# A change to a kernel

A Trainium2 kernel in raw Bass. Each change is traced through the code before it is run; then its result is given, and at the end why.

## The inputs

From the reference program:

~~~python
kernel_name = 'mk_metaformer_d2_conv_nhwc512_r4_b62b75'
~~~

The reference program's inputs, by name, type and shape:

~~~text
x: float32 [2, 16, 64, 128]
L0_conv_pos_bias: float32 [8, 64, 7]
L0_conv_W_qkv: float32 [128, 384]
L0_conv_W_out: float32 [128, 128]
L0_ffn_gate_w: float32 [8, 128]
L0_ffn_gate_b: float32 [8]
L0_ffn_sw1: float32 [2, 512, 128]
L0_ffn_sb1: float32 [2, 512]
L0_ffn_sw2: float32 [2, 128, 512]
L0_ffn_sb2: float32 [2, 128]
L0_ffn_rw1: float32 [8, 512, 128]
L0_ffn_rb1: float32 [8, 512]
L0_ffn_rw2: float32 [8, 128, 512]
L0_ffn_rb2: float32 [8, 128]
L1_conv_mask: float32 [1, 16, 1, 64, 64]
L1_conv_Wq: float32 [128, 128]
L1_conv_bq: float32 [128]
L1_conv_Wk: float32 [128, 128]
L1_conv_bk: float32 [128]
L1_conv_Wv: float32 [128, 128]
L1_conv_bv: float32 [128]
L1_conv_Wp: float32 [128, 128]
L1_conv_bp: float32 [128]
L1_conv_pos_bias: float32 [8, 64, 64]
L1_ffn_gate_w: float32 [8, 128]
L1_ffn_base_w1: float32 [8, 256, 128]
L1_ffn_spline_w1: float32 [8, 256, 128, 8]
L1_ffn_scaler_w1: float32 [8, 256, 128]
L1_ffn_base_w2: float32 [8, 256, 128]
L1_ffn_spline_w2: float32 [8, 256, 128, 8]
L1_ffn_scaler_w2: float32 [8, 256, 128]
L1_ffn_base_w3: float32 [8, 128, 256]
L1_ffn_spline_w3: float32 [8, 128, 256, 8]
L1_ffn_scaler_w3: float32 [8, 128, 256]
~~~

## The kernel

This version passes the check below. Parts that the changes do not touch are left out, as marked.

~~~python
from contextlib import ExitStack
import concourse.bass as bass
import numpy as np
from concourse import mybir
F32 = mybir.dt.float32
U32 = mybir.dt.uint32
F32R = mybir.dt.float32r
I32 = mybir.dt.int32
ACT = mybir.ActivationFunctionType
ALU = mybir.AluOpType
X = mybir.AxisListType.X
P = 128
TOKENS = 2048
TILES = TOKENS // P
GROUP = 4
TURNS = TILES // GROUP
HEADS = 8
DK = 16
PAIRS = HEADS // 2
BLK = 64
# ... lines 21 to 23 left out
EXPERTS = 8
SHARED = 2
FF0 = 512
CH0 = FF0 // P
ROW0 = 2 * FF0 + CH0
FF1 = 256
CH1 = FF1 // P
BASES = 8
# ... lines 32 to 38 left out
CHOICES = 2
SLOT_TILES = CHOICES * TOKENS // P + EXPERTS - 1
SPARE = P
PAIRED = CHOICES * TILES
# ... lines 43 to 49 left out
C_HALF = C_HEAD + HEADS
# ... lines 51 to 60 left out
    def __init__(self, sem, per_turn, credit=0):
        self.sem, self.per_turn, self.credit = sem, per_turn, credit
# ... lines 63 to 67 left out
    def __init__(self, sem, times=1, unroll=2, before=2):
        self.sem, self.times, self.unroll = sem, times, unroll
# ... lines 70 to 72 left out
    def wait(self, eng, turn, n, part=None):
# ... lines 74 to 76 left out
    def __init__(self, eng, sem, turn=0, per_turn=0, done=0):
        self.eng, self.sem, self.turn, self.per_turn, self.done = eng, sem, turn, per_turn, done
    def after(self, ins):
        ins.then_inc(self.sem, 1)
        self.done += 1
        self.eng.wait_ge(self.sem, self.turn * self.per_turn + self.done if self.per_turn else self.done)
def layer_norm_stats(sb, sem, tag, x_sb, eps, stats=None, arrivals=None):
# ... lines 84 to 110 left out
def attention(nc, sem, tag, x_sb, consts, load, arrived, keys, bias_of, fill, w, eps, next_stats,
              x_stats=None, x_arrivals=None):
    V_BUFFERS = 8
    L_BUFFERS = 3
    ident = consts[:, C_ID:C_ID + P]
    bq, bk, bv, bp = w.get("bq"), w.get("bk"), w.get("bv"), w.get("bp")
    with ExitStack() as own:
        def sb(name, shape, dt=F32):
            return own.enter_context(nc.sbuf_tensor(f"{tag}_{name}", shape, dt))
        def two(name, shape):
            return [sb(f"{name}{i}", shape) for i in range(2)]
        def ps(name, shape):
            return own.enter_context(nc.psum_tensor(f"{tag}_{name}", shape, F32))
# ... lines 124 to 130 left out
        probs = [sb(f"probs{i}", [P, HEADS, keys]) for i in range(L_BUFFERS)]
# ... lines 132 to 164 left out
        mixed = sem("mixed")
# ... lines 166 to 168 left out
        added = sem("added")
        measured = sem("measured")
# ... lines 171 to 178 left out
        def after(eng, count, n):
            if n >= 0:
                eng.wait_ge(count, n + 1)
        with nc.Block() as block:
# ... lines 183 to 186 left out
            def _(eng):
# ... lines 188 to 215 left out
                def turn_probs(n):
                    after(eng, norm_p, n)
                    after(eng, probsT_ok, n - 1)
                    for hp in range(PAIRS):
                        mm = eng.transpose(ps_P[:, hp, :], weights[n % 2][:, 2 * hp:2 * hp + 2, :], ident)
                    mm.then_inc(probs_turned, 1)
                @stage
                def mix(n):
# ... lines 224 to 228 left out
                    for hp in range(PAIRS):
                        cols = slice(2 * DK * hp, 2 * DK * (hp + 1))
                        for b in range(2):
                            rows = slice(b * BLK, (b + 1) * BLK)
                            for r in range(2):
                                mm = eng.matmul(ps_Z[cols, b, 0, 0:BLK], v[n % V_BUFFERS][rows, r, cols],
# ... lines 235 to 343 left out
            def _(eng):
# ... lines 345 to 347 left out
                half = consts[:, C_HALF:C_HALF + 2]
# ... lines 349 to 384 left out
                def add_out(n):
# ... lines 386 to 388 left out
                    eng.tensor_tensor(x_sb[:, n, :], x_sb[:, n, :], ps_out, ALU.add).then_inc(added, 1)
                @stage
                def measure(n):
                    after(eng, added, n)
                    eng.sem_inc(gate, 1)
                    eng.bn_stats(next_stats[:, n, :], x_sb[:, n, :]).then_inc(measured, 1)
# ... lines 395 to 402 left out
                eng.wait_ge(measured, TILES)
class SplineWeights:
    FIRST = BASES * 2 * FF1
    BUFFERS = 3
    def __init__(self, sb, sem, d, w12_dram, w3_dram):
# ... lines 408 to 410 left out
        self.loaded = [sem(f"loaded{i}") for i in range(self.BUFFERS)]
        self.stored = [sem(f"stored{i}") for i in range(self.BUFFERS)]
        self.scaled = [sem(f"scaled{i}") for i in range(self.BUFFERS)]
        self.folded = [sem(f"folded{i}") for i in range(self.BUFFERS)]
    def load(self, eng, e):
        a = e % self.BUFFERS
        if e >= self.BUFFERS:
            eng.wait_ge(self.stored[a], 32 * (e // self.BUFFERS))
        eng.dma_start(self.raw[a][:, 0:self.FIRST], self.d["experts1"][e, :, 0:self.FIRST]).then_inc(self.loaded[a], 16)
        eng.dma_start(self.raw[a][:, self.FIRST:].rearrange("p (k c) -> p k c", k=CH1),
                      self.d["experts1"][e, :, W12:].rearrange("p (k c) -> p k c", k=CH1)[:, :, 0:BASES * P])\
           .then_inc(self.loaded[a], 16)
        eng.dma_start(self.scal[a][:, :], self.d["scalers1"][e, :, :]).then_inc(self.loaded[a], 16)
    def views(self, e):
        raw, scal = self.raw[e % self.BUFFERS], self.scal[e % self.BUFFERS]
        return (raw[:, 0:self.FIRST].rearrange("p (c o) -> p c o", c=BASES), scal[:, 0:SCAL12],
# ... lines 427 to 437 stand in the diff
        eng.tensor_tensor(first[:, 0:FOLDS, :], first[:, 0:FOLDS, :], first[:, FOLDS:, :], ALU.subtract)\
           .then_inc(self.folded[a], 1)
        eng.wait_ge(self.scaled[a], 2 * (e // self.BUFFERS) + 2)
        for k in range(CH1):
            eng.tensor_tensor(last[:, k, 0:FOLDS, :], last[:, k, 0:FOLDS, :], last[:, k, FOLDS:, :],
                              ALU.subtract).then_inc(self.folded[a], 1)
    def store(self, eng, e):
        a = e % self.BUFFERS
        eng.wait_ge(self.folded[a], (1 + CH1) * (e // self.BUFFERS + 1))
        rows = slice(e * P, (e + 1) * P)
        eng.dma_start(self.w12_dram[rows, :], self.raw[a][:, 0:self.FIRST]).then_inc(self.stored[a], 16)
        eng.dma_start(self.w3_dram[rows, :], self.raw[a][:, self.FIRST:]).then_inc(self.stored[a], 16)
    def all_stored(self, eng):
        for a in range(self.BUFFERS):
            eng.wait_ge(self.stored[a], 32 * len(range(a, EXPERTS, self.BUFFERS)))
def top_two(eng, chain, sb, scores, far, smaller_first, tag):
# ... lines 454 to 457 left out
    first = sb(f"{tag}_first", [P, TILES])
    others = sb(f"{tag}_others", wide)
    order = smaller_first.unsqueeze(1).to_broadcast(wide)
    for k in range(CHOICES):
# ... lines 462 to 468 left out
        chain.after(eng.tensor_tensor(choice[:, k, :, :], level[:, :, :], first[:, :].unsqueeze(2).to_broadcast(wide),
                                      ALU.is_equal))
    return choice, best
def gelu_experts(nc, ctx, x_sb, consts, d, splines, wt, gate, b2, pos1, mask1, s_w, s_small, lane_hot, window_bias,
                 normed_dram, routed_dram, own_sem, to_clear, stats):
    ident = consts[:, C_ID:C_ID + P]
    with ExitStack() as own:
        def sb(name, shape, dt=F32):
            return own.enter_context(nc.sbuf_tensor(f"f0_{name}", shape, dt))
        def ps(name, shape):
            return own.enter_context(nc.psum_tensor(f"f0_{name}", shape, F32))
        sem = own_sem
# ... lines 481 to 487 stand in the diff
        nT = sb("nT", [P, TILES, P])
        probs = sb("probs", wide)
        top = sb("top", [P, TILES])
        mix = sb("mix", [P, TILES, ALL])
        mixT = xn[0:ALL, :, :]
        hid = [sb(f"hid{i}", [P, CH0, GROUP * P]) for i in range(2)]
        chosen = sb("chosen", wide)
        smaller_first = sb("smaller_first", [P, EXPERTS])
        goes_on = sb("goes_on", [P, EXPERTS, TILES])
        picked = sb("picked", [P, CHOICES, TILES, EXPERTS])
        base = sb("base", wide)
        total = sb("total", [P, EXPERTS, TILES])
        upto = sb("upto", [P, EXPERTS, TILES])
        many = sb("many", [P, EXPERTS, TILES])
# ... lines 502 to 508 stand in the diff
        slot_i = sb("slot_i", [P, CHOICES, TILES], I32)
# ... lines 510 to 524 stand in the diff
        ps_dn = [ps(f"ps_dn{i}", [P, GROUP, P]) for i in range(3)]
        ps_t = ps("ps_t", [P, GROUP, P])
# ... lines 527 to 538 stand in the diff
        gated = sem("gated")
        s_shift = sem("s_shift")
        s_exp = sem("s_exp")
        chosen_ok = sem("chosen_ok")
        counted = sem("counted")
        mixed = sem("mixed")
# ... lines 545 to 549 left out
        tokens_ok = sem("tokens_ok")
        up = sem("up")
        acted = sem("acted")
        down = sem("down")
        added = sem("added")
# ... lines 555 to 561 stand in the diff
        h_summed = sem("h_summed")
        h_ok = sem("h_ok")
        y_summed = sem("y_summed")
        y_ok = sem("y_ok")
# ... lines 566 to 573 stand in the diff
                for s in to_clear:
                    eng.sem_clear(s)
                eng.wait_ge(normed, TILES)
                eng.dma_start(normed_dram[0:TOKENS, :].rearrange("(t p) c -> p t c", p=P), xn[:, :, :]).then_inc(kept, 16)
                eng.dma_start(normed_dram[TOKENS:, :], xn[:, 0, :]).then_inc(kept, 16)
                def lot(n):
                    return eng.value_load(lots[0:1, n:n + 1], min_val=SHARED, max_val=ALL - 1)
                def fetch(n):
                    if n >= SLOT_TILES:
                        return
                    b = n % W_BUFFERS
                    now = lot(n)
                    if n < W_BUFFERS:
                        eng.dma_start(wr[b][:, :], d["experts0"][bass.ds(now, 1), :, :]).then_inc(in_w[b], 16)
                        return
                    eng.wait_ge(y_summed, n - W_BUFFERS + 1)
                    with eng.If(now != lot(n - W_BUFFERS)):
# ... lines 591 to 610 stand in the diff
                for g in range(TURNS + 1):
                    if g >= 1:
                        eng.wait_ge(turned_out, g)
                    if g < TURNS:
                        for t in range(GROUP):
                            eng.wait_ge(normed, g * GROUP + t + 1)
                            mm = eng.transpose(turning[g % 2][:, t, :], xn[:, g * GROUP + t, :], ident)
                        mm.then_inc(turned, 1)
                    if g >= 1:
                        for t in range((g - 1) * GROUP, g * GROUP):
                            mm = eng.matmul(ps_g[:, t, :], nT[:, t, :], gate[:, 0:EXPERTS], start=True, stop=True)
                mm.then_inc(gated, 1)
                def go_up(s):
                    a, g = divmod(s, TURNS)
                    eng.wait_ge(s_w[a], 16)
                    for c in range(CH0):
                        i = s * CH0 + c
                        if i >= 3:
                            eng.wait_ge(acted, i + 1 - 3)
                        eng.matmul(ps_up[i % 3][:, :], wt[a][:, c * P:(c + 1) * P],
                                   nT[:, g * GROUP:(g + 1) * GROUP, :], start=True, stop=True).then_inc(up, 1)
                def go_down(s):
                    a, g = divmod(s, TURNS)
                    eng.wait_ge(acted, (s + 1) * CH0)
                    if s >= 3:
                        eng.wait_ge(added, s - 2)
                    if a == 1:
                        eng.wait_ge(mixT_out, g + 1)
                    for t in range(GROUP):
                        for c in range(CH0):
                            mm = eng.matmul(ps_dn[s % 3][:, t, :], hid[s % 2][:, c, t * P:(t + 1) * P],
                                            wt[a][:, FF0 + c * P:FF0 + (c + 1) * P],
                                            start=(c == 0), stop=(c == CH0 - 1 and a == 0))
                        if a == 1:
                            mm = eng.matmul(ps_dn[s % 3][:, t, :], mixT[:, g * GROUP + t, :], b2[:, :],
                                            start=False, stop=True)
                    mm.then_inc(down, 1)
                def turn_mix(g):
                    eng.wait_ge(mixed, 1)
                    if g >= 1:
                        eng.wait_ge(mixT_out, g)
                    for t in range(GROUP):
                        mm = eng.transpose(ps_t[0:ALL, t, :], mix[:, g * GROUP + t, :], ident)
                    mm.then_inc(mixT_mm, 1)
                def count():
                    eng.wait_ge(chosen_ok, 1)
                    eng.matmul(ps_before, consts[:, C_UPPER:C_UPPER + P], chosen[:, :, :], start=True, stop=True)
                    eng.matmul(ps_total, consts[:, C_ONES:C_ONES + P], chosen[:, :, :], start=True, stop=True)\
                       .then_inc(counted, 1)
                def list_slots():
# ... lines 661 to 677 stand in the diff
                        if n >= 2:
                            eng.wait_ge(x_copied, n - 1)
                        eng.transpose(ps_xT[n % 2], slot_x[n % X_BUFFERS][:, :], ident).then_inc(x_turned, 1)
                def slot_up(n):
                    if n < SLOT_TILES:
                        b = n % W_BUFFERS
                        eng.wait_ge(in_w[b], 16 * (n // W_BUFFERS + 1))
                        eng.wait_ge(x_copied, n + 1)
                        if n >= 2:
                            eng.wait_ge(h_ok, n - 1)
                        for c in range(CH0):
                            mm = eng.matmul(ps_h[n % 2][:, c, :], wr[b][:, c * P:(c + 1) * P], slot_xT[n % 2][:, :],
                                            start=True, stop=True)
                        mm.then_inc(h_summed, 1)
                def slot_down(n):
                    if n >= 0:
                        eng.wait_ge(h_ok, n + 1)
                        if n >= 2:
                            eng.wait_ge(y_ok, n - 1)
                        for c in range(CH0):
                            mm = eng.matmul(ps_y[n % 2], slot_h[n % 2][:, c, :],
# ... lines 699 to 721 stand in the diff
                for g in range(TURNS):
                    eng.wait_ge(turned, g + 1)
                    eng.activation(nT[:, g * GROUP:(g + 1) * GROUP, :], turning[g % 2][:, :, :], ACT.Copy)\
                       .then_inc(turned_out, 1)
                eng.wait_ge(s_shift, 1)
                eng.activation(probs[:, :, :], probs[:, :, :], ACT.Exp).then_inc(s_exp, 1)
                eng.preload_act_table(ACT.Gelu)
                def gelus(s):
                    a = s // TURNS
                    if s >= 2:
                        eng.wait_ge(down, s - 1)
                    for c in range(CH0):
                        i = s * CH0 + c
                        eng.wait_ge(up, i + 1)
                        eng.activation(hid[s % 2][:, c, :], ps_up[i % 3][:, :], ACT.Gelu,
                                       bias=wt[a][:, 2 * FF0 + c:2 * FF0 + c + 1]).then_inc(acted, 1)
                def copy_mix(g):
# ... lines 739 to 746 stand in the diff
                        if n >= 2:
                            eng.wait_ge(h_summed, n - 1)
                        eng.activation(slot_xT[n % 2][:, :], ps_xT[n % 2], ACT.Copy).then_inc(x_copied, 1)
                def slot_gelu(n):
                    if n < SLOT_TILES:
                        b = n % W_BUFFERS
                        eng.wait_ge(h_summed, n + 1)
                        if n >= 2:
                            eng.wait_ge(y_summed, n - 1)
                        for c in range(CH0):
                            ins = eng.activation(slot_h[n % 2][:, c, :], ps_h[n % 2][:, c, :], ACT.Gelu,
                                                 bias=wr[b][:, 2 * FF0 + c:2 * FF0 + c + 1])
                        ins.then_inc(h_ok, 1)
                def copy_y(n):
                    if n >= 0:
                        b = n % Y_BUFFERS
                        eng.wait_ge(y_summed, n + 1)
                        if n >= Y_BUFFERS:
                            eng.wait_ge(out_y[b], 16 * (n // Y_BUFFERS))
                        eng.activation(slot_y[b][:, :], ps_y[n % 2], ACT.Copy).then_inc(y_ok, 1)
                for n in range(2):
                    copy_x(n)
                for n in range(SLOT_TILES + 1):
                    slot_gelu(n)
                    copy_x(n + 2)
                    copy_y(n - 1)
                    if n in STORE:
# ... lines 774 to 782 stand in the diff
                    if n < SLOT_TILES:
                        if n >= X_BUFFERS:
                            eng.wait_ge(x_turned, n - X_BUFFERS + 1)
                        eng.sem_inc(gate_sem, 1)
# ... lines 787 to 807 stand in the diff
                starts = consts[:, C_TILE:C_TILE + SLOT_TILES]
                eng.memset(mix[:, :, 0:SHARED], 1.0)
                eng.memset(goes_on[:, :, 0:1], 0.0)
                eng.memset(goes_on[:, :, 1:], 1.0)
                eng.tensor_scalar(smaller_first[:, :], starts[:, 0:EXPERTS], -1.0, float(EXPERTS * P), ALU.mult, ALU.add)
                stats_vector(eng)
                for t in range(TILES):
                    eng.tensor_scalar(xn[:, t, :], x_sb[:, t, :], moments[:, t, 0:1], rstd[:, t:t + 1],
                                      ALU.subtract, ALU.mult).then_inc(normed, 1)
                splines.prepare(eng, 0)
                eng.wait_ge(gated, 1)
                chain.after(eng.tensor_tensor(probs[:, :, :], ps_g,
                                              gate[:, EXPERTS:].unsqueeze(1).to_broadcast(wide), ALU.add))
# ... lines 821 to 826 stand in the diff
                chain.after(eng.tensor_tensor(probs[:, :, :], probs[:, :, :],
                                              top[:, :].unsqueeze(2).to_broadcast(wide), ALU.mult))
                choice, weight = top_two(eng, chain, sb, probs[:, :, :], -4.0, smaller_first[:, :], "route")
                eng.tensor_tensor(chosen[:, :, :], choice[:, 0, :, :], choice[:, 1, :, :], ALU.add).then_inc(chosen_ok, 1)
                def add_shared(s):
                    eng.wait_ge(down, s + 1)
                    if s >= 1:
                        eng.wait_ge(added, s)
                    g = s % TURNS
# ... lines 836 to 841 stand in the diff
                flat = "p a b -> p (a b)"
                chain.after(eng.tensor_tensor_scan(upto[:, :, :].rearrange(flat), goes_on[:, :, :].rearrange(flat),
                                                   total[:, :, :].rearrange(flat), 0.0, ALU.mult, ALU.add))
# ... lines 845 to 849 left out
                chain.after(eng.tensor_tensor(
                    before[:, :, :], tiles_of[:, :].unsqueeze(1).to_broadcast(shape),
                    consts[:, C_EARLIER:C_TILE].rearrange("p (a b) -> p a b", b=EXPERTS), ALU.mult))
# ... lines 853 to 860 left out
                pairs = [P, CHOICES, TILES, EXPERTS]
                chain.after(eng.tensor_tensor(picked[:, :, :, :], choice[:, :, :, :],
                                              base[:, :, :].unsqueeze(1).to_broadcast(pairs), ALU.mult))
                chain.after(eng.tensor_reduce(slot[:, :, :], picked[:, :, :, :], X, ALU.add))
                chain.after(eng.tensor_copy(slot_i[:, :, :], slot[:, :, :]))
                chain.after(eng.tensor_scalar(slot_i[:, :, :], slot_i[:, :, :], P - 1, None, ALU.bitwise_and))
                chain.after(eng.tensor_scalar(lane[:, :, :], slot_i[:, :, :], -float(P), None, ALU.add))
                chain.after(eng.scalar_tensor_tensor(begins[:, :, :], slot[:, :, :], -float(P), lane[:, :, :],
                                                     ALU.add, ALU.subtract))
                shape = [P, CHOICES, TILES, SLOT_TILES + 1]
# ... lines 871 to 878 stand in the diff
                                      ALU.is_equal).then_inc(hot, 1)
                shape = [P, SLOT_TILES, EXPERTS]
                chain.after(eng.tensor_tensor(begun[:, :, :], start[:, :].unsqueeze(1).to_broadcast(shape),
                                              starts.unsqueeze(2).to_broadcast(shape), ALU.is_le))
# ... lines 883 to 897 stand in the diff
                                            pos1[:, :, :].unsqueeze(2).to_broadcast(shape),
                                            mask1[:, 2 * n:2 * n + 2, :].unsqueeze(1).to_broadcast(shape), ALU.add)
# ... lines 900 to 922 stand in the diff
def route(sb, sem, x_sb, consts, d, normed_dram, out, tokens, shares, lots, stats, ps_turns, ps_lists, ps_slots,
          ps_shares):
    AT_ONCE = 8
# ... lines 926 to 928 left out
    moments, rstd, stats_vector, stats_scalar = layer_norm_stats(sb, sem, "ln", x_sb, 1e-5, stats)
# ... lines 930 to 935 left out
    chosen = sb("rt_chosen", wide)
# ... lines 937 to 942 left out
    before = sb("rt_before", [P, EXPERTS, EXPERTS])
    start = sb("rt_start", [P, EXPERTS])
    begun = sb("rt_begun", [P, SLOT_TILES, EXPERTS])
# ... lines 946 to 949 left out
    slot = sb("rt_slot", [P, CHOICES, TILES])
# ... lines 951 to 953 left out
    in_tile = sb("rt_in_tile", [P, CHOICES, TILES, SLOT_TILES + 1])
    entry = sb("rt_entry", [P, CHOICES, TILES, SLOT_TILES + 1], F32R)
    share_entry = sb("rt_share_entry", [P, CHOICES, TILES, 2, SLOT_TILES + 1], F32R)
    lane_off = sb("rt_lane_off", [P, PAIRED - BY_VECTOR, P])
    lane_hot = sb("rt_lane_hot", [P, CHOICES * TILES, P], F32R)
    share_high = sb("rt_share_high", [P, CHOICES, TILES], F32R)
    share_rest = sb("rt_share_rest", [P, CHOICES, TILES])
    empty = sb("rt_empty", [P, SLOT_TILES])
# ... lines 962 to 969 left out
    chosen_ok = sem("rt_chosen_ok")
# ... lines 971 to 979 left out
    kept = sem("rt_kept")
    begun_out = sem("rt_begun_out")
    lots_ok = sem("rt_lots_ok")
    tokens_ok = sem("rt_tokens_ok")
# ... lines 984 to 992 left out
    def tensor(eng):
        eng.wait_ge(s_gate, 16)
        for g in range(TURNS + 1):
            if g >= 1:
                eng.wait_ge(turned_out, g)
            if g < TURNS:
                for t in range(GROUP):
                    eng.wait_ge(normed, g * GROUP + t + 1)
                    mm = eng.transpose(ps_turns[g % 2][:, t, :], xn[:, g * GROUP + t, :], ident)
                mm.then_inc(turned, 1)
            if g >= 1:
                for t in range((g - 1) * GROUP, g * GROUP):
                    mm = eng.matmul(ps_g[:, t, :], nT[:, t, :], gate[:, :], start=True, stop=True)
# ... lines 1006 to 1010 left out
        order = [*range(BY_VECTOR, PAIRED), *range(BY_VECTOR)]
        for i in order:
# ... lines 1013 to 1017 left out
            mm = eng.matmul(ps_slots[:, :], lane_hot[:, i, :], entry[:, k, t, :],
                            start=(i == order[0]), stop=(i == order[-1]))
        mm.then_inc(listed, 1)
    def tensor_shares(eng):
        eng.wait_ge(entered, 2)
        for i in range(PAIRED):
            k, t = divmod(i, TILES)
            mm = eng.matmul(ps_shares[:, :, :], lane_hot[:, i, :], share_entry[:, k, t, :, :],
# ... lines 1026 to 1046 left out
    def vector(eng):
        chain = Chain(eng, s_chain)
# ... lines 1049 to 1111 left out
        found = ps_slots[:, 0:SLOT_TILES]
# ... lines 1113 to 1128 left out
        chain = Chain(eng, shares_ok)
# ... lines 1130 to 1139 left out
def spline_experts(nc, ctx, x_sb, consts, ident, normed_dram, out, d, splines, slots, lots, stats, cleared):
    with ExitStack() as own:
        def sb(name, shape, dt=F32):
            return own.enter_context(nc.sbuf_tensor(f"kan_{name}", shape, dt))
        def ps(name, shape):
            return own.enter_context(nc.psum_tensor(f"kan_{name}", shape, F32))
        def sem(name):
            return cleared.pop() if cleared else ctx.enter_context(nc.semaphore(f"kan_{name}"))
# ... lines 1148 to 1183 left out
        ps_lists = ps("ps_lists", [P, GROUP * P])
        ps_slots = ps("ps_slots", [P, 3, SLOT_TILES + 1])
        in_x, in_12, in_3 = pair("in_x"), pair("in_12", 2), pair("in_3", 2)
        tokens_x = [sb(f"tokens_x{i}", [P, 1], U32) for i in range(2)]
        slots_y = [sb(f"slots_y{i}", [P, 2], U32) for i in range(2)]
        tokens_ok = count("tokens_ok")
        slots_ok = count("slots_ok")
        scattered = TileCount(sem("scattered"), 16, before=0)
        out_y = count("out_y")
# ... lines 1193 to 1195 left out
        y_ok = count("y_ok")
# ... lines 1197 to 1216 left out
        with nc.Block() as block:
# ... lines 1218 to 1224 left out
                    def fetch():
                        eng.dma_start(buffer, prepared(table[bass.ds(now, P), :])).then_inc(arrived.of(n), 16)
                        eng.dma_start(base_buffer, base_table(base[bass.ds(now, P), :])).then_inc(arrived.of(n), 16)
# ... lines 1228 to 1263 left out
            def _(eng):
# ... lines 1265 to 1284 left out
                def layer3(turn, n):
                    if exists(turn, n):
# ... lines 1287 to 1290 left out
                        for i in range(CH1 * FEAT):
# ... lines 1292 to 1294 left out
                            mm = eng.matmul(ps_y[n % 2][:, :], lhs, w3[n % 2][:, i * P:(i + 1) * P],
# ... lines 1296 to 1311 left out
            def _(eng):
# ... lines 1313 to 1354 left out
                def half(turn, n):
# ... lines 1356 to 1358 left out
                def store(turn, n):
                    if exists(turn, n):
                        ph.used.wait(eng, turn, n)
                        out_y.wait(eng, turn, n - 2)
                        slots_ok.wait(eng, turn, n)
                        eng.activation(y_sb[n % 2][:, :], ps_y[n % 2][:, :], ACT.Copy, scale=slots_y[n % 2][:, 1:2].bitcast(F32))\
                           .then_inc(y_ok.sem, 1)
# ... lines 1366 to 1442 left out
            def _(eng):
                for c in (tokens_ok, slots_ok, out_y):
                    c.give_credit(eng)
                def gather_x(turn, n):
                    if exists(turn, n):
                        px.turned.wait(eng, turn, n - 2)
                        eng.sem_inc(gate, 1)
                        if isinstance(turn, int):
                            at = 2 * turn + n
                            eng.sem_inc(tokens_ok.sem, 1)
                            token = slots[:, 0, at:at + 1]
                        else:
                            token = tokens_x[n % 2][:, 0:1]
# ... lines 1456 to 1458 left out
                        eng.indirect_dma_start(out=slot_x[n % 2][:, :], out_offset=None, in_=normed_dram,
                                               in_offset=bass.IndirectOffsetOnAxis(ap=token, axis=0))\
# ... lines 1461 to 1465 left out
                def landed_y(turn, n):
                    if exists(turn, n):
                        scattered.wait(eng, turn, n)
                        eng.sem_inc(out_y.sem, 1)
                def scatter_y(turn, n):
                    if exists(turn, n):
                        y_ok.wait(eng, turn, n)
                        slots_ok.wait(eng, turn, n)
                        eng.sem_inc(gate, 1)
                        eng.indirect_dma_start(
                            out=out, out_offset=bass.IndirectOffsetOnAxis(ap=slots_y[n % 2][:, 0:1], axis=0),
                            in_=y_sb[n % 2][:, :], in_offset=None, compute_op=ALU.add).then_inc(scattered.sem, 16)
                eng.wait_ge(kept, 32)
# ... lines 1479 to 1494 left out
def build(nc, d, out, stop=9):
    with ExitStack() as ctx:
        def sb(name, shape, dt=F32):
            return ctx.enter_context(nc.sbuf_tensor(name, shape, dt))
        def sem(name):
            return ctx.enter_context(nc.semaphore(name))
        x_sb = sb("x_sb", [P, TILES, P])
# ... lines 1502 to 1505 left out
        s_x = [sem(f"s_x{g}") for g in range(TURNS)]
        s_c = sem("s_c")
        s_w0 = sem("s_w0")
        attention_sems = {}
        gelu_sems = []
        def gelu_sem(name):
            s = sem(f"f0_{name}")
            if not name.startswith(("in_x", "in_back")):
                gelu_sems.append(s)
            return s
        def attention_sem(name):
            if name not in attention_sems:
                attention_sems[name] = sem(f"att_{name}")
            return attention_sems[name]
# ... lines 1520 to 1526 stand in the diff
        slots = sb("slots", [P, 2, SLOT_TILES], U32)
        lots = sb("lots", [P, SLOT_TILES], U32)
        prepared = ctx.enter_context(ExitStack())
        splines = SplineWeights(lambda name, shape: prepared.enter_context(nc.sbuf_tensor(f"sw_{name}", shape, F32)),
                                lambda name: sem(f"sw_{name}"), d, w12_dram, w3_dram)
        with ExitStack() as early:
            def early_sb(name, shape):
                return early.enter_context(nc.sbuf_tensor(name, shape, F32))
            wt = [early_sb(f"wt{i}", [P, ROW0]) for i in range(SHARED)]
# ... lines 1536 to 1539 left out
            s_w = [sem(f"s_wt{i}") for i in range(SHARED)]
            s_small = sem("s_small")
            with ExitStack() as own:
# ... lines 1543 to 1545 left out
                def load0(eng):
                    for g in range(TURNS):
                        at = slice(g * GROUP, (g + 1) * GROUP)
# ... lines 1549 to 1569 left out
                attention(nc, attention_sem, "a0", x_sb, consts, load0, arrived0, BLK + 2 * NEIGH,
# ... lines 1571 to 1615 left out
def layouts(i):
# ... lines 1617 to 1624 left out
    rows = keys.reshape(PAIRS, 2 * BLK, -1).transpose(1, 0, 2)
    rows = np.repeat(rows, 2, 1)
# ... lines 1627 to 1665 left out
~~~

## The check

Each version is built for the chip and then run in the instruction-level simulator with its race detector on. The run must end, and the outputs must be finite and agree with the reference within bounds. A version can fail by a data race, a semaphore race, a deadlock, NaN or inf, wrong values, a read of memory that it has not written, or a refusal by the build. The simulator fills memory that was never written with NaN and refuses most reads of bytes that still belong to an earlier tile.

## Change 1, to the kernel above

~~~diff
--- before.py
+++ after.py
@@ -427,11 +427,17 @@
                 raw[:, self.FIRST:].rearrange("p (k c o) -> p k c o", k=CH1, c=BASES),
                 scal[:, SCAL12:].rearrange("p (k o) -> p k o", k=CH1))
     def prepare(self, eng, e):
+        self.begin(eng, e)
+        self.finish(eng, e)
+    def begin(self, eng, e):
         a = e % self.BUFFERS
         first, scal12, last, scal3 = self.views(e)
         eng.wait_ge(self.loaded[a], 48 * (e // self.BUFFERS + 1))
         eng.tensor_tensor(first, first, scal12.unsqueeze(1).to_broadcast([P, BASES, 2 * FF1]), ALU.mult)\
            .then_inc(self.scaled[a], 1)
+    def finish(self, eng, e):
+        a = e % self.BUFFERS
+        first, scal12, last, scal3 = self.views(e)
         eng.tensor_tensor(last, last, scal3.unsqueeze(2).to_broadcast([P, CH1, BASES, P]), ALU.mult)\
            .then_inc(self.scaled[a], 1)
         eng.wait_ge(self.scaled[a], 2 * (e // self.BUFFERS) + 1)
@@ -481,7 +487,7 @@
         ALL = EXPERTS + SHARED
         X_BUFFERS = 6
         W_BUFFERS = 4
-        Y_BUFFERS = 3
+        Y_BUFFERS = 4
         wide = [P, TILES, EXPERTS]
         moments, rstd, stats_vector, stats_scalar = layer_norm_stats(sb, sem, "ln", x_sb, 1e-5, stats)
         xn = sb("xn", [P, TILES, P])
@@ -502,7 +508,6 @@
         tiles_of = sb("tiles_of", [P, EXPERTS])
         before = sb("before", [P, EXPERTS, EXPERTS])
         start = sb("start", [P, EXPERTS])
-        begun = sb("begun", [P, SLOT_TILES, EXPERTS])
         owner = sb("owner", [P, SLOT_TILES])
         lots = sb("lots", [P, SLOT_TILES], U32)
         slot = sb("slot", [P, CHOICES, TILES])
@@ -510,15 +515,17 @@
         lane = sb("lane", [P, CHOICES, TILES])
         begins = sb("begins", [P, CHOICES, TILES])
         in_tile = sb("in_tile", [P, CHOICES, TILES, SLOT_TILES + 1])
-        entry = sb("entry", [P, CHOICES, TILES, SLOT_TILES + 1], F32R)
+        entry = sb("entry", [P, CHOICES, TILES, 2, SLOT_TILES + 1], F32R)
         empty = sb("empty", [P, SLOT_TILES])
-        rows = sb("rows", [P, CHOICES, TILES], U32)
+        second = sb("second", [P, SLOT_TILES])
+        token = sb("token", [P, SLOT_TILES])
         tokens = sb("tokens", [P, SLOT_TILES], U32)
+        rows = sb("rows", [P, SLOT_TILES], U32)
         slot_x = [sb(f"slot_x{i}", [P, P]) for i in range(X_BUFFERS)]
         slot_xT = [sb(f"slot_xT{i}", [P, P]) for i in range(2)]
         wr = [sb(f"wr{i}", [P, ROW0]) for i in range(W_BUFFERS)]
-        back = [wr[m // (ROW0 // P)][:, m % (ROW0 // P) * P:(m % (ROW0 // P) + 1) * P] for m in range(PAIRED)]
-        BACK = 8
+        begun = wr[0][:, 0:SLOT_TILES * EXPERTS].rearrange("p (n e) -> p n e", e=EXPERTS)
+        back = [wr[g][:, 0:CHOICES * GROUP * P].rearrange("p (k t c) -> p k t c", k=CHOICES, c=P) for g in range(TURNS)]
         slot_h = [sb(f"slot_h{i}", [P, CH0, P]) for i in range(2)]
         slot_y = [sb(f"slot_y{i}", [P, P]) for i in range(Y_BUFFERS)]
         ps_up = [ps(f"ps_up{i}", [P, GROUP * P]) for i in range(3)]
@@ -527,12 +534,13 @@
         ps_lists = ps("ps_lists", [P, GROUP * P])
         ps_g, ps_before, ps_total = (ps_lists[:, i * P:(i + 1) * P].rearrange("p (t e) -> p t e", e=EXPERTS)
                                      for i in range(3))
-        ps_slots = ps_lists[:, 3 * P:3 * P + SLOT_TILES + 1]
+        ps_slots = ps_lists[:, 3 * P:3 * P + 2 * (SLOT_TILES + 1)].rearrange("p (a n) -> p a n", a=2)
         turning = [ps_t, ps_dn[0]]
         ps_xT = [ps_t[:, 0, :], ps_lists[:, 0:P]]
         ps_h = [p[:, :].rearrange("p (a b) -> p a b", a=CH0) for p in ps_up[0:2]]
         ps_y = [ps_dn[i][:, 0, :] for i in range(2)]
         STEPS = SHARED * TURNS
+        LISTED = TURNS + 1
         normed = sem("normed")
         turned = sem("turned")
         turned_out = sem("turned_out")
@@ -555,7 +563,7 @@
         kept = sem("kept")
         in_x = [sem(f"in_x{i}") for i in range(X_BUFFERS)]
         in_w = [sem(f"in_w{i}") for i in range(W_BUFFERS)]
-        in_back = [sem(f"in_back{i}") for i in range(PAIRED // BACK)]
+        back_in = [sem(f"back_in{i}") for i in range(TURNS)]
         out_y = [sem(f"out_y{i}") for i in range(Y_BUFFERS)]
         x_turned = sem("x_turned")
         x_copied = sem("x_copied")
@@ -566,8 +574,8 @@
         measured = sem("measured")
         s_chain = sem("chain")
         gate_sem = sem("gate")
-        STORE = {5: 1, 10: 2, 15: 3, 20: 4, 25: 5, 33: 6}
-        LOAD = {10: 4, 15: 5, 20: 6, 25: 7}
+        STORE = {2: 3, 7: 4, 14: 5, 20: 6, 27: 7}
+        LOAD = {2: 5, 7: 6, 12: 7}
         with nc.Block() as block:
             @block.sync
             def _(eng):
@@ -591,20 +599,20 @@
                         eng.dma_start(wr[b][:, :], d["experts0"][bass.ds(now, 1), :, :]).then_inc(in_w[b], 16)
                     with eng.Else():
                         eng.sem_inc(in_w[b], 16)
-                def store(n):
-                    if n >= 0:
-                        eng.wait_ge(y_ok, n + 1)
-                        eng.dma_start(routed_dram[n * P:(n + 1) * P, :], slot_y[n % Y_BUFFERS][:, :])\
-                           .then_inc(out_y[n % Y_BUFFERS], 16)
                 splines.store(eng, 0)
                 splines.load(eng, 3)
+                splines.store(eng, 1)
+                splines.load(eng, 4)
                 eng.wait_ge(lots_ok, 1)
-                for n in range(W_BUFFERS):
+                for n in range(SLOT_TILES + W_BUFFERS):
                     fetch(n)
-                for n in range(SLOT_TILES):
-                    fetch(n + W_BUFFERS)
-                    store(n)
-                splines.store(eng, EXPERTS - 1)
+                for b in range(Y_BUFFERS):
+                    eng.wait_ge(out_y[b], 16 * len(range(b, SLOT_TILES, Y_BUFFERS)))
+                of_choices = routed_dram[0:CHOICES * TOKENS, :].rearrange("(k t p) c -> p k t c", k=CHOICES, p=P)
+                for g in range(TURNS):
+                    for k in range(CHOICES):
+                        eng.dma_start(back[g][:, k, :, :], of_choices[:, k, g * GROUP:(g + 1) * GROUP, :])\
+                           .then_inc(back_in[g], 16)
             @block.tensor
             def _(eng):
                 eng.wait_ge(s_small, 64)
@@ -661,17 +669,20 @@
                     for i in range(PAIRED):
                         k, t = divmod(i, TILES)
                         eng.wait_ge(hot, i + 1)
-                        mm = eng.matmul(ps_slots, lane_hot[:, k, t, :], entry[:, k, t, :],
+                        mm = eng.matmul(ps_slots, lane_hot[:, k, t, :], entry[:, k, t, :, :],
                                         start=(i == 0), stop=(i == PAIRED - 1))
                     mm.then_inc(listed, 1)
-                for s in range(TURNS):
-                    go_up(s)
+                for s in range(STEPS + 1):
+                    if s < STEPS:
+                        go_up(s)
+                    if TURNS <= s < STEPS:
+                        turn_mix(s - TURNS)
                     if s >= 1:
                         go_down(s - 1)
-                    if s == 2:
+                    if s == 1:
                         count()
-                go_down(TURNS - 1)
-                list_slots()
+                    if s == LISTED:
+                        list_slots()
                 def turn_x(n):
                     if n < SLOT_TILES:
                         eng.wait_ge(in_x[n % X_BUFFERS], 16 * (n // X_BUFFERS + 1))
@@ -699,23 +710,13 @@
                                             wr[n % W_BUFFERS][:, FF0 + c * P:FF0 + (c + 1) * P],
                                             start=(c == 0), stop=(c == CH0 - 1))
                         mm.then_inc(y_summed, 1)
-                eng.wait_ge(acted, TURNS * CH0)
                 for n in range(2):
                     turn_x(n)
-                eng.wait_ge(added, TURNS)
+                eng.wait_ge(added, STEPS)
                 for n in range(SLOT_TILES + 1):
                     slot_up(n)
                     turn_x(n + 2)
                     slot_down(n - 1)
-                eng.wait_ge(h_ok, SLOT_TILES)
-                for s in range(TURNS, STEPS + 1):
-                    if s < STEPS:
-                        go_up(s)
-                        turn_mix(s - TURNS)
-                    if s == TURNS:
-                        eng.wait_ge(y_ok, SLOT_TILES)
-                    else:
-                        go_down(s - 1)
             @block.scalar
             def _(eng):
                 stats_scalar(eng)
@@ -739,8 +740,13 @@
                     eng.wait_ge(mixT_mm, g + 1)
                     eng.activation(mixT[:, g * GROUP:(g + 1) * GROUP, :], ps_t[0:ALL, :, :], ACT.Copy)\
                        .then_inc(mixT_out, 1)
-                for s in range(TURNS):
+                for s in range(STEPS):
                     gelus(s)
+                    if s == TURNS:
+                        eng.wait_ge(kept, 32)
+                    if s >= TURNS:
+                        copy_mix(s - TURNS)
+                splines.store(eng, 2)
                 def copy_x(n):
                     if n < SLOT_TILES:
                         eng.wait_ge(x_turned, n + 1)
@@ -774,9 +780,6 @@
                         splines.store(eng, STORE[n])
                     if n in LOAD:
                         splines.load(eng, LOAD[n])
-                for s in range(TURNS, STEPS):
-                    gelus(s)
-                    copy_mix(s - TURNS)
             @block.gpsimd
             def _(eng):
                 def gather(n):
@@ -787,21 +790,21 @@
                         eng.indirect_dma_start(out=slot_x[n % X_BUFFERS][:, :], out_offset=None, in_=normed_dram,
                                                in_offset=bass.IndirectOffsetOnAxis(ap=tokens[:, n:n + 1], axis=0))\
                            .then_inc(in_x[n % X_BUFFERS], 16)
-                def gather_back(m):
-                    t, k = divmod(m, CHOICES)
-                    eng.indirect_dma_start(out=back[m], out_offset=None, in_=routed_dram,
-                                           in_offset=bass.IndirectOffsetOnAxis(ap=rows[:, k, t:t + 1], axis=0))\
-                       .then_inc(in_back[m // BACK], 16)
+                def scatter(n):
+                    if n >= 0:
+                        eng.wait_ge(y_ok, n + 1)
+                        eng.sem_inc(gate_sem, 1)
+                        eng.indirect_dma_start(
+                            out=routed_dram, out_offset=bass.IndirectOffsetOnAxis(ap=rows[:, n:n + 1], axis=0),
+                            in_=slot_y[n % Y_BUFFERS][:, :], in_offset=None).then_inc(out_y[n % Y_BUFFERS], 16)
                 eng.wait_ge(kept, 32)
                 eng.wait_ge(tokens_ok, 1)
-                for n in range(SLOT_TILES):
+                for n in range(X_BUFFERS - 1):
                     gather(n)
                 eng.wait_ge(tokens_ok, 2)
-                eng.wait_ge(y_summed, SLOT_TILES)
-                for b in range(Y_BUFFERS):
-                    eng.wait_ge(out_y[b], 16 * len(range(b, SLOT_TILES, Y_BUFFERS)))
-                for m in range(PAIRED):
-                    gather_back(m)
+                for n in range(SLOT_TILES):
+                    gather(n + X_BUFFERS - 1)
+                    scatter(n)
             @block.vector
             def _(eng):
                 chain = Chain(eng, s_chain)
@@ -821,6 +824,7 @@
                 chain.after(eng.tensor_reduce(top[:, :], probs[:, :, :], X, ALU.max))
                 eng.tensor_tensor(probs[:, :, :], probs[:, :, :], top[:, :].unsqueeze(2).to_broadcast(wide),
                                   ALU.subtract).then_inc(s_shift, 1)
+                splines.begin(eng, 1)
                 eng.wait_ge(s_exp, 1)
                 chain.after(eng.tensor_reduce(top[:, :], probs[:, :, :], X, ALU.add))
                 chain.after(eng.reciprocal(top[:, :], top[:, :]))
@@ -836,6 +840,9 @@
                     at = slice(g * GROUP, (g + 1) * GROUP)
                     eng.tensor_tensor(x_sb[:, at, :], x_sb[:, at, :], ps_dn[s % 3][:, :, :], ALU.add)\
                        .then_inc(added, 1)
+                eng.wait_ge(chosen_ok, 1)
+                eng.tensor_tensor(mix[:, :, SHARED:], chosen[:, :, :], probs[:, :, :], ALU.mult).then_inc(mixed, 1)
+                splines.finish(eng, 1)
                 add_shared(0)
                 eng.wait_ge(counted, 1)
                 chain.after(eng.tensor_copy(total[:, :, :], ps_total.rearrange("p t e -> p e t")))
@@ -871,8 +878,11 @@
                 chain.after(eng.tensor_tensor(in_tile[:, :, :, :], begins[:, :, :].unsqueeze(3).to_broadcast(shape),
                                               consts[:, C_TILE:C_TILE + SLOT_TILES + 1].unsqueeze(1).unsqueeze(1)
                                               .to_broadcast(shape), ALU.is_equal))
-                chain.after(eng.tensor_tensor(entry[:, :, :, :], in_tile[:, :, :, :],
+                eng.tensor_scalar(entry[:, 0, :, 1, :], in_tile[:, 0, :, :], 0.0, None, ALU.mult)
+                eng.tensor_copy(entry[:, 1, :, 1, :], in_tile[:, 1, :, :])
+                chain.after(eng.tensor_tensor(entry[:, :, :, 0, :], in_tile[:, :, :, :],
                                               consts[:, C_TOKEN:C_SPARE].unsqueeze(1).unsqueeze(3).to_broadcast(shape), ALU.mult))
+                add_shared(1)
                 for i in range(PAIRED):
                     k, t = divmod(i, TILES)
                     eng.tensor_scalar(lane_hot[:, k, t, :], consts[:, C_ROW:C_TOKEN], lane[:, k, t:t + 1], None,
@@ -883,15 +893,23 @@
                 chain.after(eng.tensor_reduce(owner[:, :], begun[:, :, :], X, ALU.add))
                 eng.tensor_scalar(lots[:, :], owner[:, :], float(SHARED - 1), None, ALU.add).then_inc(lots_ok, 1)
                 eng.wait_ge(listed, 1)
-                found = ps_slots[:, 0:SLOT_TILES]
+                found, choice_of = ps_slots[:, 0, 0:SLOT_TILES], ps_slots[:, 1, 0:SLOT_TILES]
                 chain.after(eng.tensor_scalar(empty[:, :], found, 0.0, consts[:, C_SPARE:C_END], ALU.is_equal, ALU.mult))
-                eng.scalar_tensor_tensor(tokens[:, :], found, -1.0, empty[:, :], ALU.add, ALU.add).then_inc(tokens_ok, 1)
-                for s in range(1, TURNS):
-                    add_shared(s)
-                eng.tensor_copy(rows[:, :, :], slot[:, :, :]).then_inc(tokens_ok, 1)
-                eng.tensor_tensor(mix[:, :, SHARED:], chosen[:, :, :], probs[:, :, :], ALU.mult).then_inc(mixed, 1)
-                for e in range(1, 4):
-                    splines.prepare(eng, e)
+                chain.after(eng.scalar_tensor_tensor(token[:, :], found, -1.0, empty[:, :], ALU.add, ALU.add))
+                eng.tensor_copy(tokens[:, :], token[:, :]).then_inc(tokens_ok, 1)
+                chain.after(eng.tensor_scalar(second[:, :], found, 0.0, None, ALU.is_equal))
+                chain.after(eng.tensor_tensor(second[:, :], second[:, :], choice_of, ALU.add))
+                eng.scalar_tensor_tensor(rows[:, :], second[:, :], float(TOKENS), token[:, :], ALU.mult, ALU.add)\
+                   .then_inc(tokens_ok, 1)
+                add_shared(2)
+                add_shared(3)
+                splines.prepare(eng, 2)
+                add_shared(4)
+                add_shared(5)
+                splines.begin(eng, 3)
+                add_shared(6)
+                splines.finish(eng, 3)
+                add_shared(7)
                 shape = [P, PAIRS, 2, BLK]
                 for n in range(WINDOWS // 2):
                     ins = eng.tensor_tensor(window_bias[:, n, :, :].rearrange("p (h b) k -> p h b k", b=2),
@@ -900,23 +918,23 @@
                 chain.after(ins)
                 for e in range(4, EXPERTS):
                     splines.prepare(eng, e)
-                def add_routed(j):
-                    eng.wait_ge(in_back[j], 16 * BACK)
-                    for m in range(j * BACK, (j + 1) * BACK):
-                        t, k = divmod(m, CHOICES)
-                        if k >= 1:
-                            eng.wait_ge(measured, m)
-                        xt = x_sb[:, t, :]
-                        eng.scalar_tensor_tensor(xt, back[m], weight[:, k, t:t + 1], xt, ALU.mult, ALU.add)\
-                           .then_inc(measured, 1)
+                eng.wait_ge(added, STEPS)
+                def add_routed(g):
+                    eng.wait_ge(back_in[g], 16 * CHOICES)
+                    for t in range(GROUP):
+                        for k in range(CHOICES):
+                            if k >= 1:
+                                eng.wait_ge(measured, CHOICES * (g * GROUP + t) + 1)
+                            at = g * GROUP + t
+                            xt = x_sb[:, at, :]
+                            eng.scalar_tensor_tensor(xt, back[g][:, k, t, :], weight[:, k, at:at + 1], xt,
+                                                     ALU.mult, ALU.add).then_inc(measured, 1)
                 def measure(g):
                     eng.wait_ge(measured, CHOICES * GROUP * (g + 1))
                     for t in range(g * GROUP, (g + 1) * GROUP):
                         ins = eng.bn_stats(stats[:, t, :], x_sb[:, t, :])
                     return ins
                 for g in range(TURNS):
-                    add_shared(TURNS + g)
-                    eng.wait_ge(added, TURNS + g + 1)
                     add_routed(g)
                     ins = measure(g)
                 chain.after(ins)
@@ -1520,7 +1538,7 @@
         w12_dram = nc.dram_tensor("w12_dram", (EXPERTS * P, SplineWeights.FIRST), F32).ap()
         w3_dram = nc.dram_tensor("w3_dram", (EXPERTS * P, CH1 * BASES * P), F32).ap()
         normed_dram = nc.dram_tensor("normed_dram", (TOKENS + SPARE, P), F32).ap()
-        routed_dram = nc.dram_tensor("routed_dram", (SLOT_TILES * P, P), F32).ap()
+        routed_dram = nc.dram_tensor("routed_dram", (CHOICES * TOKENS + SPARE, P), F32).ap()
         with nc.sbuf_tensor("lane_hot", [P, CHOICES, TILES, P], F32R) as lane_hot:
             pass
         window_bias = sb("window_bias", [P, WINDOWS // 2, HEADS, BLK])
~~~

### Trace

1. Hunks in order.
- `prepare` splits into `begin` and `finish`; same instructions, `loaded`, `scaled`.
- `Y_BUFFERS` 3 to 4: `slot_y`, `out_y`.
- `begun` loses its own tile and becomes a view of `wr[0]`.
- `entry` doubles; `second`, `token` are new; `rows` becomes `[P, SLOT_TILES]`; `back[g]` is a view of `wr[g]`.
- `ps_slots` widens to 2×40 columns of `ps_lists`; `LISTED = 5`.
- `in_back` becomes `back_in`; new `STORE`, `LOAD`.
- Sync: store 1 and load 4 move ahead of `lots_ok`; plain DMAs fill `back`.
- Tensor: all 8 shared steps come first, `count` at s=1, `list_slots` at s=5; `acted` and `h_ok` waits go.
- Scalar: 8 `gelus`, `copy_mix`, a `kept` wait, `splines.store(eng, 2)`.
- GpSimd: `scatter` to `routed_dram` by `rows`.
- Vector: `mix` earlier, `add_shared` spread out, new index arithmetic.
- `routed_dram` has 4224 rows.

2. Shapes. `SLOT_TILES` = 32+8−1 = 39, `TURNS` = 4, `STEPS` = 8, `ROW0` = 1028. `begun` takes 312 columns and `back[g]` takes 1024, both within 1028. `ps_slots` covers columns 384 to 463 of 512, one bank. SBUF grows by 5120 B (`entry`), 512 B (`slot_y`), two small tiles (`second`, `token`) and the wider `rows`, less 1248 B for `begun`; the total cannot be formed. The new vector operands each take at most one PSUM input.

3. Tensor order, by hand.
- s=0: `go_up(0)`.
- s=1: `go_up(1)`, `go_down(0)`, `count`.
- s=2, 3: `go_up`, then `go_down(1)`, `go_down(2)`.
- s=4: `go_up(4)`, `turn_mix(0)`, `go_down(3)`.
- s=5: `go_up(5)`, `turn_mix(1)`, `go_down(4)`, `list_slots`.

`go_down(3)` has `if s >= 3: eng.wait_ge(added, s - 2)`, so `added` ≥ 1. `go_down(4)` has s=4 and needs `added` ≥ 2, plus `mixT_out` ≥ 1.

4. Vector order. It runs `mix`, `finish(1)`, `add_shared(0)`, the wait on `counted`, the chain, `add_shared(1)`, the `hot` loop, `lots_ok`, then `eng.wait_ge(listed, 1)`. Can `listed` arrive? `list_slots` follows `go_down(4)`, which needs `added` ≥ 2. `add_shared(1)` precedes the `listed` wait and needs `down` ≥ 2, given at s=2. `go_down(5)` needs `added` ≥ 3 and comes after `list_slots`; `add_shared(2)` follows `listed`. `hot` and `mixed` are raised before the `listed` wait. No cycle forms here.

5. Scalar. `copy_mix(0)` follows `gelus(4)` and needs `mixT_mm` ≥ 1 from `turn_mix(0)` at s=4. `turn_mix(1)` needs `mixT_out` ≥ 1, supplied by `copy_mix(0)`. `gelus(5)` needs `down` ≥ 4, from `go_down(3)`. At the end `gelus(7)` needs `down` ≥ 6 and `go_down(7)` needs `added` ≥ 5, `mixT_out` ≥ 4; all are reachable. `mixT` aliases `xn`, which the `normed_dram` DMAs read; `eng.wait_ge(kept, 32)` orders the first `copy_mix` after both.

6. Spline ring, buffer a = e % 3.
- Sync `store(1)` waits `folded[1]` ≥ 3, from `finish(1)`, ahead of `add_shared(0)`. `load(4)` waits `stored[1]` ≥ 32.
- Scalar `store(2)` waits `folded[2]` ≥ 3. `prepare(2)` follows `add_shared(3)`, which needs only `down` ≥ 4.
- n=2: `store(3)` needs `folded[0]` ≥ 6 from `finish(3)`; `load(5)` needs `stored[2]` ≥ 32.
- n=7: `store(4)`, then `load(6)` needs `stored[0]` ≥ 64, from n=2.
- n=12: `load(7)` needs `stored[1]` ≥ 64, from n=7.
- `store(5)`, `store(6)`, `store(7)` wait on `prepare` 5, 6, 7, whose loads are issued earlier.

All 8 experts are stored once, and `scaled` counts keep two increments per expert.

7. PSUM banks after the removed waits.
- `ps_t`: `turn_x(0)` overwrites what `copy_mix(3)` reads. `go_down(7)` waits `mixT_out` ≥ 4 earlier on tensor, which orders it.
- `ps_lists`: `turn_x(1)` writes columns 0:128 while vector reads `ps_slots` in the same bank. It waits on `in_x[1]`, hence on `tokens_ok` ≥ 1 only, and the reads of `found` and `choice_of` for `second` come later. But `go_down(5)` waited `added` ≥ 3, and `add_shared(2)` is issued after those chained reads, so the bank is free.
- `count` at s=1 writes the bank of `ps_g` after `chosen_ok`, downstream of the `ps_g` read.
- `list_slots` waits on `hot`, raised after the chain; lines 845 to 860 that read `ps_before` are partly left out.
- `ps_h` and `ps_y`: `go_down(7)` waits `acted` ≥ 32, and `eng.wait_ge(added, STEPS)` frees `ps_dn`.

8. `begun` in `wr[0]`. Vector writes it, the chained reduce reads it, then `lots_ok` rises; `fetch(0)` follows `eng.wait_ge(lots_ok, 1)`. Ordered by that wait.

9. `back[g]` over `wr[g]`. Sync waits `out_y` for 160, 160, 160, 144 (10, 10, 10, 9 tiles). Each scatter follows `y_ok`, `y_summed` and `h_ok`, so every reader of `wr` is done. The last fetch into each buffer was awaited through `in_w` by `slot_up`. `back_in[g]` gets two DMAs and the wait is for the full 32. The `measured` wait for g=3, t=3, k=1 is 31, the k=0 increment of tile 15.

10. The two unchained `entry` writes. `entry[:, 0, :, 1, :]` and `entry[:, 1, :, 1, :]` read `in_tile` after its chain wait and carry no increment. The three writes touch disjoint columns. The matmul reads them after `hot`, raised by later vector instructions. The Trainium skill, "PSUM — Partial Sum Buffer", states that the VectorE queue is strict FIFO and that an engine-attached increment fires on completion; the chained third write and `hot` both follow them. The same holds for `lane_hot`, where `hot` counts completions.

11. Scatter indices. A filled slot has `found` = token+1, so `rows` = choice×2048 + token, unique across slots. An empty slot has `second` = 1+0, and `token` = −1 + spare. The gather into the 2176 rows of `normed_dram` puts that `token` at 2048+p if the spare constant is per partition; its definition is left out. Then `rows` = 4096+p, inside 4224 and unique within one DMA, as the Trainium skill, "DMA: Bandwidth & Descriptors", requires. Rows 0 to 4095 are each written once, so `back` reads no unwritten row.

12. Do scatters of different tiles collide in the spare rows? `scatter(n)` waits only on `y_ok`, and `copy_y(n)` waits on `out_y` only for scatter n−4. Tiles with empty lanes one or two apart write the same rows 4096+p unordered. Those rows are never read, so values stand. Whether the detector reports runtime-indexed writes that overlap, the Trainium skill does not say. This is a real unordered pair: with 39 tiles for 32 tiles of data, trailing empty tiles are likely, and they are adjacent. In `spline_experts`, `store` waits on `out_y` at n−2, and the order of `landed_y` against `scatter_y` is left out.

13. GpSimd and counts. `gather(n+5)` needs `x_turned` ≥ n, and `scatter(n)` needs `y_ok` ≥ n+1. `copy_y(n)` waits `out_y[b]` for scatter n−4, so each `out_y` has one DMA in flight. `turn_x(n+2)` needs a gather issued three trips earlier. No stall.

14. Forecast. No deadlock, bank conflict, index fault or unwritten read appears in the printed lines. One access pair is left open: concurrent scatters into the spare rows of `routed_dram`, with no wait between `scatter(n)` and `scatter(n+1)`. Empty lanes in neighbouring tiles are close to certain, the same DMA page says only a completion semaphore orders two DMAs, and the check counts DRAM accesses. The version is expected to fail by a data race there; a pass follows only if such writes go unreported.

Verdict before the run: it fails with a data race (chance of passing: 45 in 100).

### Result

The version failed with a data race.

~~~text
RaceCondition: Single-core race (core 0)
WRITE(routed_dram) without proper synchronization with prior op WRITE(routed_dram) that updates f0_out_y0 to 16, but this WRITE only waited on f0_out_y0 >= 0. Both are SDMA packets (numbered per (queue, engine) ring, over the whole run, in the order their producers registered them): prior is packet #6 on SWDGE queue 0 (qPoolDynamic) engine 8; current is packet #8 on SWDGE queue 0 (qPoolDynamic) engine 8: same ring (engine 8), but no packet from #6 up to (not including) #8 carries DMB or WB, and a bit on the later packet itself orders nothing before it. Remedy: DMB or WB on the earlier packet ( [cut]
Prior Instruction I-4394 :  PL DMACopy out=[dt.float32@routed_dram_set:[[128, 4224], [1, 128]]] in=[dt.float32@f0_slot_y0_set:[[128, 128], [1, 128]], dt.uint32@f0_rows_set:[[39, 128], [1, 1]], R[Pool_last_index_4392]] queue=qPoolDynamic mode=Copy oob_is_err=True cce_op=AluOpType.bypass single_packet=False ant_dge_precooked=False  update:S[f0_out_y0]+=16
Current Instruction I-4404 :  PL DMACopy out=[dt.float32@routed_dram_set:[[128, 4224], [1, 128]]] in=[dt.float32@f0_slot_y1_set:[[128, 128], [1, 128]], dt.uint32@f0_rows_set+1:[[39, 128], [1, 1]], R[Pool_last_index_4402]] queue=qPoolDynamic mode=Copy oob_is_err=True cce_op=AluOpType.bypass single_packet=False ant_dge_precooked=False  update:S[f0_out_y1]+=16
~~~

## Trying a fix

Step 12 found it: I-4394 is `scatter(0)`, I-4404 `scatter(1)`, and the latter waited on `f0_out_y0` >= 0. Each scatter must wait for its predecessor's full 16. Likely also, `gelu_sem` keeps semaphores raised by GpSimd DMAs from reuse; `out_y` is now one.

~~~diff
--- before.py
+++ after.py
@@ -794,4 +794,6 @@
                     if n >= 0:
                         eng.wait_ge(y_ok, n + 1)
+                        if n >= 1:
+                            eng.wait_ge(out_y[(n - 1) % Y_BUFFERS], 16 * ((n - 1) // Y_BUFFERS + 1))
                         eng.sem_inc(gate_sem, 1)
                         eng.indirect_dma_start(
@@ -1529,5 +1531,5 @@
         def gelu_sem(name):
             s = sem(f"f0_{name}")
-            if not name.startswith(("in_x", "in_back")):
+            if not name.startswith(("in_x", "out_y")):
                 gelu_sems.append(s)
             return s
~~~

The new wait orders all scatters one after another, whichever rows they name. It closes no cycle, since the awaited scatter was issued a trip earlier. Four `out_y` leave the reusable semaphores and four `back_in` join them, so against the passing kernel the reusable ones rise by one and the total does not grow through the exclusion. The main risk is a fault in the last phase, which the race hid, or in left-out lines. Chance of passing: 76 in 100.

The patched version passed the check.

The run confirms that a wait for the previous scatter's full 16 cures the fault for the check; nothing was run on a chip. It gives up the overlap of neighbouring scatters, and it orders more than the rows call for: filled slots name distinct rows, and `of_choices` reads none of the spare ones. "Step 12 found it" holds for the missing wait. The `out_y` exclusion was not tested alone; why `gelu_sem` leaves names out was inferred, partly from left-out lines.

## Why change 1 failed

The deciding rule is in the Trainium skill, "DMA: Bandwidth & Descriptors": a shared queue and engine do not order two DMAs' writes, and the completion semaphore does. Nothing supplied that wait: `scatter(1)` waits for `y_ok` ≥ 2, and `copy_y` first waits on `out_y` at n=4.

Both scatters declare all 4224 rows of `routed_dram` as output. Filled slots get distinct rows. Tiles 0 and 1 can share spare rows only if the first two routed experts each hold under 128 of 4096 choices, against a mean of 512. The routing counts are not printed.

Before the change the stores were static and disjoint, `routed_dram[n * P:(n + 1) * P, :]`, and needed no order among themselves.

A chip would likely be unharmed (not run): only spare rows can collide, and `of_choices` reads rows below 4096.

On a chip. Only the checker objects to this; by the code and the pages no harm to the result on a chip follows (not run).

The trace in hindsight. Steps 12 and 14 found the missing wait between `scatter(n)` and `scatter(n+1)`, but placed the overlap in "trailing empty tiles". The reported pair is tiles 0 and 1. Step 12 decided the forecast. Its doubt whether the detector reports such indirect scatters is settled for this pair: it does.

Step 6 is false in "needs only `down` ≥ 4": `add_shared(3)` also waits for `added` ≥ 3. Step 11 rested on the left-out spare constant, step 7 partly on left-out reads of `ps_before`, step 12 on a guess about empty tiles. The trace named no second fault, and the run of the patched version showed none.

To carry over. When static, disjoint DMA stores are replaced by indirect scatters into one DRAM tensor and two scatters can write the same row, check that each scatter is ordered, directly or through another engine's wait, after the full completion count of the previous scatter into that tensor. A wait that only frees the source buffer several trips back leaves neighbouring scatters unordered. On a chip the order matters only where two scatters can write the same row and the value left there is used.
